# A change to a kernel

A Trainium2 kernel in raw Bass. Each change is traced through the code before it is run; then its result is given, and at the end why.

## The inputs

From the reference program:

~~~python
kernel_name = 'mk_gnn_resnorm_d4_gnn_r16_0a25a1'
~~~

The reference program's inputs, by name, type and shape:

~~~text
x: float32 [3125, 256]
src: int32 [53125]
dst: int32 [53125]
edge_type_3: int32 [53125]
edge_type_8: int32 [53125]
edge_weight: float32 [53125]
node_type_4: int32 [3125]
L0_gnn_W: float32 [256, 256]
L0_gnn_M: float32 [256, 256]
L1_gnn_W0: float32 [256, 256]
L1_gnn_al0: float32 [4, 64]
L1_gnn_ar0: float32 [4, 64]
L1_gnn_b0: float32 [256]
L1_gnn_W1: float32 [256, 256]
L1_gnn_al1: float32 [4, 64]
L1_gnn_ar1: float32 [4, 64]
L1_gnn_b1: float32 [256]
L2_gnn_W_Q: float32 [3, 4, 8, 32, 32]
L2_gnn_W_K: float32 [3, 4, 8, 32, 32]
L2_gnn_W_V: float32 [3, 4, 8, 32, 32]
L2_gnn_W_E: float32 [3, 3, 8, 32, 32]
L2_gnn_mu: float32 [3, 8, 3]
L2_gnn_Wo: float32 [3, 256, 256]
L2_gnn_bo: float32 [3, 256]
L2_gnn_ln1_g: float32 [3, 256]
L2_gnn_ln1_b: float32 [3, 256]
L2_gnn_ln2_g: float32 [3, 256]
L2_gnn_ln2_b: float32 [3, 256]
L2_gnn_w1: float32 [3, 256, 1024]
L2_gnn_b1: float32 [3, 1024]
L2_gnn_w2: float32 [3, 1024, 256]
L2_gnn_b2: float32 [3, 256]
L2_gnn_out_g: float32 [256]
L2_gnn_out_b: float32 [256]
L3_gnn_weight: float32 [8, 8192]
~~~

## The kernel

This version passes the check below. Parts that the changes do not touch are left out, as marked.

~~~python
from collections import namedtuple
from contextlib import ExitStack, contextmanager
import numpy as np
import concourse.bass as bass
from concourse import mybir
F32 = mybir.dt.float32
BF16 = mybir.dt.bfloat16
I32 = mybir.dt.int32
ALU = mybir.AluOpType
ACT = mybir.ActivationFunctionType
AX = mybir.AxisListType
P = 128
N = 3125
D = 256
# ... lines 15 to 49 left out
class Link:
    def __init__(self, eng, sem, idle=None):
        self.idle = idle
        self.eng, self.sem, self.base, self.n, self.i, self.per = eng, sem, 0, 0, None, 0
    def do(self, ins):
        ins.then_inc(self.sem, 1)
        self.n += 1
        return self.n
    def wait(self, at=None):
        v = self.base + (self.n if at is None else at)
        self.eng.wait_ge(self.sem, v if self.i is None else self.i * self.per + v)
# ... lines 61 to 74 left out
def build(nc, io):
    out = io["out"]
# ... lines 77 to 104 left out
    H = keep("H", [P, T, D])
# ... lines 106 to 108 left out
    def stage():
        with nc.cleanup_on_exit():
            with ExitStack() as st:
                class S:
# ... lines 113 to 116 left out
                    def sem(self, name):
                        return nc.alloc_semaphore(nc.make_name(name, True))
# ... lines 119 to 126 left out
    def bc(ap, axis, n):
# ... lines 128 to 130 left out
        return v.to_broadcast(shape)
    with stage() as s:
        s_c, s_z, s_i = s.sem("c"), s.sem("z"), s.sem("i")
# ... lines 134 to 153 left out
    with ExitStack() as sorting:
# ... lines 155 to 159 left out
        with stage() as s:
# ... lines 161 to 166 left out
            s_in, s_p, s_r, s_v, s_t, s_pad, s_fill, s_d, s_si = (s.sem(n) for n in ("in", "p", "r", "v", "t", "pad", "fill", "d", "si"))
            most, whole = (RG - 1) * RP * EP, (EJ - 1) * EP
            with nc.Block() as blk:
                @blk.scalar
                def _(e):
                    e.wait_ge(s_fill, 2)
                    for to, name in ((rows_i[:, 2, :], "edge_type_3"), (rows_i[:, 3, :], "edge_type_8"), (rows[:, F_W, :], "edge_weight")):
                        e.dma_start(to[:, 0:(RG - 1) * EP].rearrange("p (g e) -> p g e", g=RG - 1),
                                    io[name][0:most].rearrange("(g p e) -> p g e", g=RG - 1, p=RP)).then_inc(s_in, 16)
                        e.dma_start(to[0:RP - 1, (RG - 1) * EP:RG * EP],
                                    io[name][most:whole].rearrange("(p e) -> p e", p=RP - 1)).then_inc(s_in, 16)
                        e.dma_start(to[RP - 1:RP, (RG - 1) * EP:(RG - 1) * EP + LASTCOL],
                                    io[name][whole:E].unsqueeze(0)).then_inc(s_in, 16)
                    e.wait_ge(s_in, 240)
                    e.dma_start(X[:, 0:T - 1, :], io["x"][0:(T - 1) * P, :].rearrange("(t p) d -> p t d", p=P)
                                ).then_inc(s_d, 16)
                    e.dma_start(X[0:TAIL, T - 1, :], io["x"][(T - 1) * P:N, :]).then_inc(s_d, 16)
                    e.wait_ge(s_d, 32)
                @blk.sync
                def _(e):
                    def load(to, name):
                        e.dma_start(to[:, 0:(RG - 1) * EP].rearrange("p (g e) -> p g e", g=RG - 1),
                                    io[name][0:most].rearrange("(g p e) -> p g e", g=RG - 1, p=RP)).then_inc(s_in, 16)
                        e.dma_start(to[0:RP - 1, (RG - 1) * EP:RG * EP],
                                    io[name][most:whole].rearrange("(p e) -> p e", p=RP - 1)).then_inc(s_in, 16)
                        e.dma_start(to[RP - 1:RP, (RG - 1) * EP:(RG - 1) * EP + LASTCOL],
                                    io[name][whole:E].unsqueeze(0)).then_inc(s_in, 16)
# ... lines 194 to 245 left out
        with stage() as s:
            oh = s.sb("oh", [EP, 2, SORT_J, P], BF16)
            pc = [s.ps(f"pc{k}", [P, 512]) for k in range(2)]
            s_o, s_m, s_e = (s.sem(n) for n in ("o", "m", "e"))
            with nc.Block() as blk:
# ... lines 251 to 260 left out
                def _(e):
                    def step(u, par, i):
                        e.wait_ge(s_o, u + 1)
                        e.wait_ge(s_e, u + 1)
# ... lines 265 to 271 left out
                def _(e):
                    e.sem_inc(s_e, 2)
                    def step(u, par, i):
                        e.wait_ge(s_m, u + 3)
                        nc.scalar.copy(pref[:, :, bass.ds(u * SORT_J + 1, SORT_J)],
                                       pc[par][:, 0:SORT_J * T].rearrange("p (j t) -> p t j", t=T)).then_inc(s_e, 1)
                    steps(e, NSORT, step)
        with stage() as s:
# ... lines 280 to 301 left out
            s_vp, s_up, s_tp, s_mp, s_pr, s_qt, s_qm = (s.sem(n) for n in ("vp", "up", "tp", "mp", "pr", "qt", "qm"))
            s_qp, s_qn, s_ts, s_kt = (s.sem(n) for n in ("qp", "qn", "ts", "kt"))
# ... lines 304 to 324 left out
            py = s.ps("py", [P, 512])
# ... lines 326 to 328 left out
            s_tri, s_o, s_t, s_a, s_l, s_v, s_f, s_r, s_go, s_out = (
                s.sem(n) for n in ("tri", "o", "t", "a", "l", "v", "f", "r", "go", "out"))
            s_w, s_xt, s_xe, s_py, s_pw, s_ey, s_ew, s_ti, s_tz, s_tr, s_tt, s_ab = (
                s.sem(n) for n in ("w", "xt", "xe", "py", "pw", "ey", "ew", "ti", "tz", "tr", "tt", "ab"))
            s_d = [s.sem("d0"), s.sem("d1")]
            s_yo = [s.sem("yo0"), s.sem("yo1")]
            with nc.Block() as blk:
                @blk.sync
                def _(e):
                    def load(u):
# ... lines 339 to 341 left out
                        e.dma_start(drow[:, u % 2, :, :].rearrange("p j e -> p (j e)")[:, 0:n],
                                    io["dst"][u * SORT_J * EP:u * SORT_J * EP + n].unsqueeze(0)
                                    .to_broadcast([EP, n])).then_inc(s_d[u % 2], 16)
# ... lines 345 to 349 left out
                    e.dma_start(W[:, 0, :, :], io["L0_gnn_W"].rearrange("(h p) m -> p h m", p=P)).then_inc(s_w, 16)
                    e.dma_start(W[:, 1, :, :], io["L0_gnn_M"].rearrange("(h p) m -> p h m", p=P)).then_inc(s_w, 16)
                    e.wait_ge(s_tz, 1)
                    e.dma_start(ty_i[0:T - 1, :], io["node_type_4"][0:(T - 1) * P].rearrange("(t p) -> t p", p=P)).then_inc(s_ti, 16)
                    e.dma_start(ty_i[T - 1:T, 0:TAIL], io["node_type_4"][(T - 1) * P:N].unsqueeze(0)).then_inc(s_ti, 16)
# ... lines 355 to 429 left out
                def _(e):
                    def rows(t):
                        e.wait_ge(s_pw, t + 1)
                        nc.scalar.copy(H[:, t, :] if t < T else beyond_h[:, :], pw[:, 0:D]).then_inc(s_ew, 1)
# ... lines 434 to 471 left out
                def _(e):
# ... lines 473 to 491 left out
                    for u in range(NSORT):
# ... lines 493 to 541 left out
                        e.wait_ge(s_d[u % 2], u // 2 * 16 + 16)
# ... lines 543 to 601 left out
    def attend(Qs, heads, row, at_k, idx, table, scratch, lay, plus=None):
# ... lines 603 to 616 left out
        with stage() as s:
            if dots:
                ring = s.sb("ring", [P, NEAR, (RW + 1) * W8])
                far = H[:, :, :].rearrange("p t d -> p (t d)")[:, 0:(WC - NEAR) * (RW + 1) * W8].rearrange("p (c x) -> p c x", c=WC - NEAR)
# ... lines 621 to 625 left out
            else:
                ring = s.sb("ring", [P, RW, WC, row])
# ... lines 628 to 645 left out
            if plus is not None:
                bb = s.sb("bb", [P, D])
                s_bb = s.sem("bb")
# ... lines 649 to 654 left out
            (s_go, s_oh, s_ev, s_q, s_mul, s_red, s_T1, s_Gm, s_eg, s_T5, s_fac, s_fc, s_ex, s_m, s_pp,
             s_acc, s_d, s_ma, s_ab, s_ac, s_max) = (s.sem(n) for n in (
                 "go", "oh", "ev", "q", "mul", "red", "T1", "Gm", "eg", "T5", "fac", "fc", "ex", "m", "pp",
                 "acc", "d", "ma", "ab", "ac", "max"))
            s_mp, s_df, s_gr = s.sem("mp"), s.sem("df"), s.sem("gr")
            s_g = [[s.sem(f"g{b}{q}") for q in range(NQ)] for b in range(RW)]
            s_lo = [s.sem(f"lo{k}") for k in range(LOB)]
            with nc.Block() as blk:
                @blk.sync
                def _(e):
                    if plus is not None:
                        e.dma_start(bb[:, :], plus[1].unsqueeze(0).to_broadcast([P, D])).then_inc(s_bb, 16)
                    for k in range(2 * nw - (NQ - quads(nw - 1)) // 2):
                        if k >= LOB:
                            e.wait_ge(s_q, NP // 2 * (k - LOB + 1))
                        e.dma_start(oht[:, k % LOB, :], lo_row[:, k * NHALF:(k + 1) * NHALF].to_broadcast([P, NHALF])
                                    ).then_inc(s_lo[k % LOB], 16)
                @blk.gpsimd
                def _(e):
                    for w in range(nw):
                        for q in range(quads(w)):
                            if dots and w >= RW - 1:
                                e.wait_ge(s_pp, (w + 3 - RW) * NU + QU * (q + 1))
                            elif w >= RW:
# ... lines 679 to 683 left out
                            for c in range(4 * q, 4 * q + 4):
                                nc.gpsimd.indirect_dma_start(
                                    out=one(w, c, 0, row), out_offset=None, in_=table,
# ... lines 687 to 689 left out
                def _(e):
# ... lines 691 to 740 left out
                    def agg(w, n):
# ... lines 742 to 747 left out
                        elif n % QU == 0:
# ... lines 749 to 758 left out
                    for r in range(nw + 2):
                        for kind, p in order_t:
                            if kind == "l" and r + 1 < nw:
                                tn = tiles(r + 1)
                            elif kind == "Q" and 0 < r < nw and p < quads(r):
                                qrows(r, tl, p)
                            elif kind == "h" and 0 < r < nw:
                                qhalf(r, tl, p)
                            elif kind == "n" and r + 1 < nw:
                                qhalf(r + 1, tn, p)
                            elif kind == "G" and r >= 2:
# ... lines 770 to 772 left out
                            elif kind == "C" and 0 < r <= nw:
# ... lines 774 to 835 left out
                def _(e):
                    C, M = Link(e, s_d), Link(e, s_ma)
# ... lines 838 to 871 left out
                    def residual(t):
                        if t == 0:
                            e.wait_ge(s_bb, 16)
                        nc.vector.tensor_tensor(H[:, t, :], plus[0][:, t, :], bb[:, :], ALU.add)
# ... lines 876 to 934 left out
                    for r in range(nw + 2):
                        b = r - 2
                        for kind, p in order_v:
                            if kind == "s" and r < nw:
                                dot(r, p)
                            elif kind == "R" and r < nw:
                                red(r, p)
                            elif kind == "L" and r < nw:
                                leaky(r)
                            elif kind == "B" and r < T:
                                residual(r)
                            elif kind == "D" and 0 < r <= nw:
                                (D1, D2, D3)[p - 1](r - 1)
                            elif kind == "W" and b >= 0 and p < quads(b):
                                weigh(b, 4 * p, 4 * p + (2 if dots and p == NQ - 1 else 4)).then_inc(s_m, 1)
                            elif kind == "P" and b >= 1:
                                add(b - 1, tl, p)
                            elif kind == "t" and b >= 0:
                                tl = tiles(b)
                                rescale(b, tl)
                            elif kind == "A" and b >= 0 and p < count(b):
# ... lines 956 to 962 left out
    def sum_edges(idx, table, lo_s, tile_, w_s=None, sort=None):
        with stage() as s:
# ... lines 965 to 968 left out
            s_oh, s_p, s_v, s_ab, s_rl, s_go = (s.sem(n) for n in ("oh", "p", "v", "ab", "rl", "go"))
            if sort:
# ... lines 971 to 989 left out
                (s_in, s_ip, s_t, s_tp, s_w, s_gr, s_pv, s_y, s_yp, s_r, s_l, s_b, s_lo, s_lop, s_src, s_los, s_h, s_ld, s_lp, s_kt,
                 s_pn, s_x, s_xp) = (s.sem(n) for n in (
# ... lines 992 to 999 left out
            s_g = [[s.sem(f"g{b}{k}") for k in range(BP)] for b in range(RB)]
# ... lines 1001 to 1003 left out
            with nc.Block() as blk:
# ... lines 1005 to 1054 left out
                def _(e):
                    if sort:
# ... lines 1057 to 1081 left out
                        for nw, parts, at in ((NWS, part_s, 0), (NW, part_p, part_s)):
                            e.wait_ge(s_l, 2 if at else 1)
                            for k in range(parts):
                                n = min(LW, nw - LW * k)
                                nc.tensor.matmul(pp[(at + k) % 8][:, 0:n * 2 * LH], ones_r[:, :],
                                                 row_l[:, LW * k:LW * k + n, :, :].rearrange("o w h e -> o (w h e)"), start=True, stop=True
                                                 ).then_inc(s_b, 1)
# ... lines 1089 to 1101 left out
                def _(e):
                    if sort:
                        nc.scalar.copy(acc[:, :, 0:D], H[:, :, :]).then_inc(s_h, 1)
# ... lines 1105 to 1136 left out
                def _(e):
                    if sort:
# ... lines 1139 to 1186 left out
                        def spread(a, nw, parts, at):
                            for k in range(parts):
                                n = min(LW, nw - LW * k)
                                e.wait_ge(s_b, at + k + 1)
# ... lines 1191 to 1226 left out
    KT = 5
    assert T % KT == 0 and NSORT == T + 1
    mv = keep("mv", [P, T, 2])
    WZ = D + 2 * HD
    def z_stage(first, name, Qs):
        src = X if first else H
        ok = lambda t: 0 <= t < T
        with stage() as s:
# ... lines 1235 to 1240 left out
            s_o = [s.sem(f"o{k}") for k in range(3)]
# ... lines 1242 to 1250 left out
            (s_w, s_ww, s_v, s_va, s_sq, s_rs, s_x, s_t, s_xe, s_m, s_z, s_er, s_y, s_z0, s_ez) = (s.sem(n) for n in (
                "w", "ww", "v", "va", "sq", "rs", "x", "t", "xe", "m", "z", "er", "y", "z0", "ez"))
            with nc.Block() as blk:
                @blk.sync
                def _(e):
                    e.dma_start(W[:, :, 0:D], io["L1_gnn_W" + name].rearrange("(h p) m -> p h m", p=P)).then_inc(s_w, 16)
                    for j, a in enumerate(("al", "ar")):
                        e.dma_start(ab[:, j, :], io["L1_gnn_" + a + name].rearrange("h d -> (h d)").unsqueeze(0).to_broadcast([P, D])
# ... lines 1259 to 1265 left out
                def _(e):
                    for t in range(T):
                        e.wait_ge(s_va if first else s_y, t + 1)
# ... lines 1269 to 1291 left out
                def _(e):
                    for u in range(-1, T + 4):
                        if first and ok(u):
                            e.wait_ge(s_va, u + 1)
# ... lines 1296 to 1316 left out
                def _(e):
# ... lines 1318 to 1321 left out
                    for u in range(-1, T + 2):
                        if first:
                            if ok(u):
                                L.step(nc.vector.scalar_tensor_tensor(X[:, u, :], acc[:, u, 0:D], 0.0, X[:, u, :], ALU.max, ALU.add))
                                L.step(nc.vector.bn_stats(st[:, u % 2, :], X[:, u, :]))
                                nc.vector.bn_aggr(mv[:, u, :], st[:, u % 2, :]).then_inc(s_va, 1)
                            t = u - 1
                            if ok(t):
# ... lines 1330 to 1332 left out
                                e.wait_ge(s_va, t + 1)
                                nc.vector.tensor_scalar(X[:, t, :], X[:, t, :], mv[:, t, 0:1], rs[:, t:t + 1],
                                                        ALU.subtract, ALU.mult).then_inc(s_x, 1)
                        else:
                            t = u + 1
                            if ok(t):
                                for h in range(4):
                                    c = slice(h * D // 4, (h + 1) * D // 4)
                                    last = nc.vector.scalar_tensor_tensor(Y[:, t % 3, c], acc[:, t, c], r[:, t, h:h + 1], H[:, t, c],
                                                                          ALU.mult, ALU.add)
                                last.then_inc(s_y, 1)
                            if ok(u):
                                e.wait_ge(s_ez, u + 1)
                                L.step(nc.vector.tensor_scalar(Y[:, u % 3, :], Y[:, u % 3, :], 0.0, None, ALU.max))
                                nc.vector.scalar_tensor_tensor(H[:, u, :], Z[:, u % 3, :], -1.0, Y[:, u % 3, :], ALU.add, ALU.add
# ... lines 1348 to 1361 left out
    def gnn1(src_i, lay):
        for first, name, plus in ((True, "0", (X, io["L1_gnn_b0"])), (False, "1", (H, io["L1_gnn_b1"]))):
# ... lines 1364 to 1370 left out
    HALFS = range(2)
    NR = 8
    FB = 4 * D // P
    HBANKS = [range(0, 3), range(3, 6), range(6, 8)]
    def dense_stage(l, nxt, Qs=None, idx8_i=None, w_s=None, lay=None, lo_s=None, tile_=None):
        front, end = l is not None, nxt is None
        with stage() as s:
            steps_ = range(-1 if front else -2, T + 11)
            ok = lambda t: 0 <= t < T
            tail = [s.ps(f"tail{k}", [P, 512]) for k in range(4)]
            s_v, s_xm, s_f, s_xt, s_gm, s_kv, s_q, s_h, s_z, s_q0 = (s.sem(n) for n in (
                "v", "xm", "f", "xt", "gm", "kv", "q", "h", "z", "q0"))
            s_sq = s.sem("sq")
            if front:
                w1 = s.sb("w1", [P, 2, 4 * D])
                w2 = s.sb("w2", [P, FB, D])
                Wo = s.sb("Wo", [P, 2, D])
                b1 = s.sb("b1", [P, FB])
                rows = s.sb("rows", [P, 8, D])
                bo, b2, g1, c1, g2, c2, og, ob = (rows[:, k, :] for k in range(8))
                r = s.sb("r", [P, T, HD])
                xa = s.sb("xa", [P, 2, D])
                xc = s.sb("xc", [P, 2, D])
                hT = s.sb("hT", [P, 2, FB, P])
                R1 = s.sb("R1", [P, 4, D])
                st = s.sb("st", [P, 4, 6])
                mva = s.sb("mva", [P, 2, 4, 2])
                rs = s.sb("rs", [P, 2, 4])
                pac = s.ps("pac", [P, 512])
# ... lines 1400 to 1410 stand in the diff
                r = s.sb("r", [P, T, HD])
                Y = s.sb("Y", [P, 3, D])
                Z = s.sb("Z", [P, 3, D])
                st = s.sb("st", [P, 2, 6])
                s_kx, s_y, s_z0, s_ez, s_va, s_kt = (s.sem(n) for n in ("kx", "y", "z0", "ez", "va", "kt"))
            if not end:
                W = s.sb("W", [P, HD, KW])
                WK = s.sb("WK", [P, HD, HW])
                WKT = s.sb("WKT", [HW, HD, P])
                WE = s.sb("WE", [HW, NE, HD, HW])
                mus = s.sb("mus", [P, HD, NE])
                q1 = s.sb("q1", [P, D])
                room = (X[:, :, :].rearrange("p t d -> p (t d)") if front else s.sb("room", [P, 26 * D])[:, :])
                xm = room[:, 0:8 * D].rearrange("p (b h m x) -> p b h m x", b=2, h=HD, m=NT)
                xT = room[:, 8 * D:16 * D].rearrange("p (b h n) -> p b h n", b=2, h=HD)
                kv = room[:, 16 * D:26 * D].rearrange("p (b c h x) -> p b c h x", b=2, h=HD, x=HW)
                s_wp, s_wq, s_mu, s_t, s_e2, s_m2, s_wt = (s.sem(n) for n in ("wp", "wq", "mu", "t", "e2", "m2", "wt"))
                s_o = [s.sem("o0"), s.sem("o1")]
                pt, po = tail[0], tail[1:4]
            else:
                NHS = 5
                W3 = s.sb("W3", [P, 2, NR, P])
                hs = s.sb("hs", [P, NHS, NR, D])
                xx = s.sb("xx", [P, 2, D])
                s_kx, s_w3, s_x, s_x3, s_y, s_fx, s_xx, s_g3, s_cd, s_ca = (
                    s.sem(n) for n in ("kx", "w3", "x", "x3", "y", "fx", "xx", "g3", "cd", "ca"))
                s_kt = s.sem("kt")
                s_ho = [s.sem(f"ho{k}") for k in range(NHS)]
                pt, p3 = tail[0], tail[1:4]
            def kinds(u):
                k = [n for n, d in enumerate((1, 5, 6, 7) if end else (1, 5)) if ok(u - d)]
                return (k[0], k[-1] + 1) if k else (0, 0)
            if front:
                n_va, n_sq = {}, {}
                c = d = 0
                for u in steps_:
                    k0, k1 = kinds(u)
                    c, d = c + k1 - k0, d + (k1 > k0)
                    n_va[u], n_sq[u] = c, d
            with nc.Block() as blk:
                @blk.sync
                def _(e):
                    row = lambda name: io["L2_gnn_" + name][l:l + 1, :]
                    def back(k):
# ... lines 1455 to 1468 stand in the diff
                            e.dma_start(rows[:, k, :], row(name).to_broadcast([P, D])).then_inc(s_g2, 16)
                        for k in range(2, T // KT):
                            back(k)
                        for k, name in ((6, "out_g"), (7, "out_b")):
                            if end:
                                e.dma_start(rows[:, k, :], io["L2_gnn_" + name].unsqueeze(0).to_broadcast([P, D])).then_inc(s_g2, 16)
                    if not end:
                        for t in range(NT) if not front else ():
                            e.dma_start(WK[t * HW:(t + 1) * HW, :, :],
                                        io["L2_gnn_W_K"][nxt, t, :, :, :].rearrange("h d x -> d h x")).then_inc(s_wp, 16)
                        for t in range(NE) if not front else ():
                            e.dma_start(WE[:, t, :, :], io["L2_gnn_W_E"][nxt, t, :, :, :].rearrange("h d x -> d h x")
                                        ).then_inc(s_wp, 16)
                        e.dma_start(mus[:, :, :].rearrange("p h t -> p (h t)"),
                                    io["L2_gnn_mu"][nxt:nxt + 1, :, :].rearrange("o h t -> o (h t)").to_broadcast([P, HD * NE])
                                    ).then_inc(s_mu, 16)
                        for t in range(NT):
                            for name, a in (("W_Q", 0), ("W_V", HW)):
                                e.dma_start(W[t * HW:(t + 1) * HW, :, a:a + HW],
                                            io["L2_gnn_" + name][nxt, t, :, :, :].rearrange("h d x -> d h x")).then_inc(s_wq, 16)
                    else:
                        e.dma_start(X[:, 0:T, :].rearrange("p t d -> p (t d)"), keep_x).then_inc(s_kx, 16)
                        e.dma_start(idx8_i[:, :], keep_i8).then_inc(s_kx, 16)
                        e.dma_start(w_s[:, :], keep_w).then_inc(s_kx, 16)
                        e.dma_start(lo_s[:, :], keep_lo).then_inc(s_kt, 16)
                        e.dma_start(tile_[:, :], keep_ts).then_inc(s_kt, 16)
                        e.wait_ge(s_z, 1)
                        for c in range(4):
                            for h in HALFS:
                                a = io["L3_gnn_weight"].rearrange("r (b i o) -> b i r o", b=HD, i=HW)[4 * h + c]
# ... lines 1499 to 1504 left out
                    for t in range(T):
                        if not front and t % 5 == 0:
                            e.wait_ge(s_h, t + 5)
                            e.dma_start(keep_x[:, t * D:(t + 5) * D], H[:, t:t + 5, :].rearrange("p t d -> p (t d)")).then_inc(s_kx, 16)
                        if not end:
# ... lines 1510 to 1515 left out
                            if front and t % KT == KT - 1:
                                e.wait_ge(s_h, t + 1)
                                e.dma_start(keep_h[:, (t + 1 - KT) * D:(t + 1) * D],
                                            H[:, t + 1 - KT:t + 1, :].rearrange("p t d -> p (t d)")).then_inc(s_kh, 16)
                        else:
                            e.wait_ge(s_cd, 2 * t + 2)
                            e.wait_ge(s_ca, 2 * t + 2)
                            e.dma_start(tab_h.rearrange("(r t p) d -> p r t d", r=NR, p=P)[:, :, t, :], hs[:, t % NHS, :, :]
                                        ).then_inc(s_ho[t % NHS], 16)
                    if not end:
                        e.wait_ge(s_o[0], 32 * ((T + 1) // 2))
                        e.wait_ge(s_o[1], 32 * (T // 2))
                        if not front:
                            e.wait_ge(s_kx, 16 * (T // 5))
                            e.wait_ge(s_kt, 64)
                        else:
                            e.wait_ge(s_kh, 16 * (T // KT))
                    else:
                        e.wait_ge(s_kt, 32)
                        for k in range(NHS):
                            e.wait_ge(s_ho[k], 16 * (T // NHS))
                @blk.gpsimd
                def _(e):
                    if end:
                        nc.gpsimd.memset(W3[:, :, :, :], 0.0).then_inc(s_z, 1)
                    for u in steps_:
                        if front and ok(u + 1):
# ... lines 1543 to 1549 stand in the diff
                        if not end and ok(t):
                            e.wait_ge(s_xa if front else s_y, t + 1)
                            nc.gpsimd.memset(acc[:, t, :], 0.0)
                        t = u - 8
                        if end and ok(t):
                            e.wait_ge(s_x, t + 1)
                            nc.gpsimd.tensor_copy(acc[:, t, 0:D], X[:, t, :])
                        t = u - 1
# ... lines 1558 to 1564 stand in the diff
                        t = u - 5
                        if not end and ok(t):
                            e.wait_ge(s_h, t + 1)
                            if t >= 2:
                                e.wait_ge(s_f, 2 * t - 2)
                            nc.gpsimd.tensor_tensor(
                                xm[:, t % 2, :, :, :], bc(H[:, t, :].rearrange("p (h x) -> p h x", h=HD), 2, NT),
                                bc(bc(masks[:, t, :], 1, HD), 3, HW), ALU.mult).then_inc(s_xm, 1)
                @blk.tensor
                def _(e):
                    def A(t):
                        e.wait_ge(s_n, t + 1)
                        if ok(t - 3):
                            e.wait_ge(s_xc, t - 2)
                        elif t >= 1:
                            e.wait_ge(s_xa, t)
                        for h in HALFS:
                            last = nc.tensor.transpose(pac[:, h * P:(h + 1) * P], acc[:, t, h * P:(h + 1) * P], ident[:, :])
                        last.then_inc(s_ta, 1)
                    def B(t):
                        if t == 0:
                            e.wait_ge(s_wo, 16)
                        e.wait_ge(s_xa, t + 1)
                        if ok(t - 4):
                            e.wait_ge(s_pe, t - 3)
                        elif t >= 1:
                            e.wait_ge(s_pb, t)
                        for h in HALFS:
                            last = nc.tensor.matmul(pbe[:, 0:D], xa[:, t % 2, h * P:(h + 1) * P], Wo[:, h, :],
                                                    start=(h == 0), stop=(h == 1))
                        last.then_inc(s_b, 1)
                    def C(t):
                        e.wait_ge(s_l1, t + 1)
                        if ok(t + 2):
                            e.wait_ge(s_xa, t + 3)
                        else:
                            e.wait_ge(s_xc, t)
                        for h in HALFS:
# ... lines 1603 to 1610 stand in the diff
                        for f in range(4):
                            for h in HALFS:
                                fb = 4 * g + f
                                last = nc.tensor.matmul(ph[g][:, f * P:(f + 1) * P], w1[:, h, fb * P:(fb + 1) * P],
                                                        xc[:, t % 2, h * P:(h + 1) * P], start=(h == 0), stop=(h == 1))
                        last.then_inc(s_d, 1)
                    def E_(t):
                        if t == 0:
                            e.wait_ge(s_w2, 16)
                        e.wait_ge(s_ge, 2 * t + 2)
                        if ok(t + 3):
                            e.wait_ge(s_pb, t + 4)
                        else:
                            e.wait_ge(s_pe, t)
                        for f in range(FB):
                            last = nc.tensor.matmul(pbe[:, 0:D], hT[:, t % 2, f, :], w2[:, f, :],
                                                    start=(f == 0), stop=(f == FB - 1))
                        last.then_inc(s_e, 1)
                    def F_(t, k):
                        e.wait_ge(s_xm, t + 1)
                        if 2 * t + k >= 1:
                            e.wait_ge(s_xt, 2 * t + k)
                        for j in range(4):
                            last = nc.tensor.transpose(pt[:, j * P:(j + 1) * P],
                                                       xm[:, t % 2, 4 * k + j, :, :].rearrange("p m x -> p (m x)"), ident[:, :])
# ... lines 1636 to 1648 left out
                    def FX(t):
# ... lines 1650 to 1652 left out
                        for h in HALFS:
# ... lines 1654 to 1712 left out
                def _(e):
                    if front and not end:
                        for t in range(NT):
                            e.dma_start(WK[t * HW:(t + 1) * HW, :, :],
                                        io["L2_gnn_W_K"][nxt, t, :, :, :].rearrange("h d x -> d h x")).then_inc(s_wp, 16)
                        for t in range(NE):
                            e.dma_start(WE[:, t, :, :], io["L2_gnn_W_E"][nxt, t, :, :, :].rearrange("h d x -> d h x")
                                        ).then_inc(s_wp, 16)
                    def EA(t):
                        e.wait_ge(s_ta, t + 1)
                        if t >= 2:
                            e.wait_ge(s_b, t - 1)
                        nc.scalar.copy(xa[:, t % 2, :], pac[:, 0:D]).then_inc(s_xa, 1)
                    def SQ(u):
                        k0, k1 = kinds(u)
                        if k1 > k0:
                            e.wait_ge(s_va, n_va[u])
                            if u - 2 in n_sq and n_sq[u - 2]:
                                e.wait_ge(s_rc, n_sq[u - 2])
                            nc.scalar.activation(rs[:, u % 2, k0:k1], mva[:, u % 2, k0:k1, 1], ACT.Sqrt, bias=eps_c[:, :]
                                                 ).then_inc(s_sq, 1)
                    def GE(t, g):
                        e.wait_ge(s_d, 2 * t + g + 1)
                        if t >= 2:
                            e.wait_ge(s_e, t - 1)
                        for f in range(4):
                            last = nc.scalar.activation(hT[:, t % 2, 4 * g + f, :], ph[g][:, f * P:(f + 1) * P], ACT.Gelu,
                                                        bias=b1[:, 4 * g + f:4 * g + f + 1])
                        last.then_inc(s_ge, 1)
                    def EC(t):
                        e.wait_ge(s_tc, t + 1)
                        if t >= 2:
                            e.wait_ge(s_d, 2 * t - 2)
                        nc.scalar.copy(xc[:, t % 2, :], pac[:, 0:D]).then_inc(s_xc, 1)
# ... lines 1747 to 1766 left out
                    def H3(t, c):
                        e.wait_ge(s_g3, 4 * t + c + 1)
                        if t >= NHS:
                            e.wait_ge(s_ho[t % NHS], 16 * (t // NHS))
                        h, j = c // 2, c % 2
                        nc.scalar.copy(hs[:, t % NHS, 4 * j:4 * j + 4, h * P:(h + 1) * P],
                                       p3[(4 * t + c) % 3][:, :].rearrange("p (r x) -> p r x", r=4)).then_inc(s_ca, 1)
                    for u in steps_:
                        t = u + 1
                        if not front and ok(t):
                            e.wait_ge(s_y, t + 1)
                            nc.scalar.activation(Z[:, t % 3, :], Y[:, t % 3, :], ACT.Relu, scale=-1.0).then_inc(s_z0, 1)
                            e.wait_ge(s_z0, t + 1)
                            nc.scalar.activation(Z[:, t % 3, :], Z[:, t % 3, :], ACT.Exp, scale=-1.0).then_inc(s_ez, 1)
                        if not front and ok(u) and u % 5 == 4:
                            e.wait_ge(s_va, u + 1)
                            nc.scalar.activation(rs0[:, u - 4:u + 1], mv[:, u - 4:u + 1, 1], ACT.Sqrt, bias=eps_c[:, :]
                                                 ).then_inc(s_sq, 1)
                        if not end and u == 3:
                            for k in range(2):
                                e.wait_ge(s_t, k + 1)
                                nc.scalar.copy(WKT[:, 4 * k:4 * k + 4, :].rearrange("p j x -> p (j x)"), tail[k][0:HW, :]
                                               ).then_inc(s_e2, 1)
                        if front:
                            if ok(u):
# ... lines 1792 to 1798 stand in the diff
                            EF(u - 6, 0)
                        if end and ok(u - 9):
                            H3(u - 9, 1)
                        if front:
                            if ok(u - 3):
                                GE(u - 3, 1)
                            if ok(u - 2):
                                EC(u - 2)
                        if not end and ok(u - 6):
                            EF(u - 6, 1)
                        if end and ok(u - 8):
                            EX(u - 8)
                        if not end and ok(u - 7):
                            KV(u - 7)
                        if end and ok(u - 9):
                            H3(u - 9, 3)
                @blk.vector
                def _(e):
                    L = Link(e, s_v)
                    def N(t):
                        nc.vector.tensor_tensor(acc[:, t, 0:D].rearrange("p (h x) -> p h x", h=HD),
                                                acc[:, t, 0:D].rearrange("p (h x) -> p h x", h=HD),
                                                bc(r[:, t, :], 2, HW), ALU.mult).then_inc(s_n, 1)
                    def QR(t):
                        e.wait_ge(s_q0, t + 1)
# ... lines 1824 to 1841 left out
                    for u in steps_:
# ... lines 1843 to 1853 left out
                        if front:
                            tb, te, t3, t4, par = u - 1, u - 5, u - 6, u - 7, u % 2
                            k0, k1 = kinds(u)
                            if ok(te):
                                e.wait_ge(s_e, te + 1)
                                e.wait_ge(s_r1, te + 1)
                                nc.vector.tensor_tensor(H[:, te, :], pbe[:, 0:D], R1[:, te % 4, :], ALU.add).then_inc(s_pe, 1)
                            if ok(tb):
                                e.wait_ge(s_b, tb + 1)
                                e.wait_ge(s_hb, tb + 1)
                                nc.vector.tensor_tensor(H[:, tb, :], pbe[:, 0:D], H[:, tb, :], ALU.add).then_inc(s_pb, 1)
                            if end and ok(t3):
                                L.do(nc.vector.bn_stats(st[:, 2, :], H[:, t3, :]))
# ... lines 1867 to 1870 left out
                            if ok(te):
                                e.wait_ge(s_pe, te + 1)
                                L.do(nc.vector.bn_stats(st[:, 1, :], H[:, te, :]))
                            if ok(tb):
                                e.wait_ge(s_pb, tb + 1)
                                L.do(nc.vector.bn_stats(st[:, 0, :], H[:, tb, :]))
                            if k1 > k0:
                                L.wait()
                                for k in reversed(range(k0, k1)):
                                    nc.vector.bn_aggr(mva[:, par, k, :], st[:, k, :]).then_inc(s_va, 1)
                        if not front:
                            t = u + 1
                            if ok(t):
                                for h in range(4):
                                    c = slice(h * D // 4, (h + 1) * D // 4)
                                    last = nc.vector.scalar_tensor_tensor(Y[:, t % 3, c], acc[:, t, c], r[:, t, h:h + 1], H[:, t, c],
                                                                          ALU.mult, ALU.add)
                                last.then_inc(s_y, 1)
                            if ok(u):
                                e.wait_ge(s_ez, u + 1)
                                L.step(nc.vector.scalar_tensor_tensor(Y[:, u % 3, :], Y[:, u % 3, :], 0.0, Z[:, u % 3, :],
                                                                      ALU.max, ALU.add))
                                L.step(nc.vector.scalar_tensor_tensor(X[:, u, :], Y[:, u % 3, :], -1.0, X[:, u, :],
                                                                      ALU.add, ALU.add))
                                L.step(nc.vector.bn_stats(st[:, u % 2, :], X[:, u, :]))
                                nc.vector.bn_aggr(mv[:, u, :], st[:, u % 2, :]).then_inc(s_va, 1)
                            if u >= 5 and u % 5 == 0 and u <= T:
                                e.wait_ge(s_sq, u // 5)
                                e.wait_ge(s_va, u)
                                L.step(nc.vector.reciprocal(rs0[:, u - 5:u], rs0[:, u - 5:u]))
                                for t in range(u - 5, u):
                                    nc.vector.tensor_scalar(H[:, t, :], X[:, t, :], mv[:, t, 0:1], rs0[:, t:t + 1],
                                                            ALU.subtract, ALU.mult).then_inc(s_h, 1)
                        if not end and ok(u - 8):
                            QR(u - 8)
                        if end and ok(u - 9):
# ... lines 1907 to 1913 stand in the diff
                            nc.vector.reciprocal(rs[:, par, k0:k1], rs[:, par, k0:k1]).then_inc(s_rc, 1)
                            e.wait_ge(s_rc, n_sq[u])
                            e.wait_ge(s_va, n_va[u])
                            def first_half(t, k, g):
                                L.do(nc.vector.scalar_tensor_tensor(H[:, t, :], H[:, t, :], mva[:, par, k, 0:1], g,
                                                                    ALU.subtract, ALU.mult))
                            def second_half(t, k, c):
                                return nc.vector.scalar_tensor_tensor(H[:, t, :], H[:, t, :], rs[:, par, k:k + 1], c,
                                                                      ALU.mult, ALU.add)
                            if ok(tb):
                                first_half(tb, 0, g1)
                            if ok(te):
                                first_half(te, 1, g2)
                            if end and ok(t3):
                                first_half(t3, 2, og)
                            if end and ok(t4):
                                nc.vector.tensor_scalar(X[:, t4, :], X[:, t4, :], mva[:, par, 3, 0:1], rs[:, par, 3:4],
                                                        ALU.subtract, ALU.mult).then_inc(s_x, 1)
                            L.wait()
                            if ok(tb):
                                second_half(tb, 0, c1).then_inc(s_l1, 1)
                            if ok(te):
                                second_half(te, 1, c2).then_inc(s_h, 1)
                            if end and ok(t3):
                                second_half(t3, 2, ob).then_inc(s_y, 1)
# ... lines 1939 to 1941 left out
                                nc.vector.tensor_tensor(X[:, t3, :], X[:, t3, :], H[:, t3, :], ALU.add).then_inc(s_x3, 1)
# ... lines 1943 to 1956 left out
    def gnn3():
# ... lines 1958 to 1964 left out
        with stage() as s:
# ... lines 1966 to 1968 left out
            s_v, s_va, s_sq, s_rs, s_x, s_y, s_o = (s.sem(n) for n in ("v", "va", "sq", "rs", "x", "y", "o"))
            NG = T // KT
            OWN = 2
            with nc.Block() as blk:
                @blk.sync
                def _(e):
                    for g in range(NG):
                        if g < NG - 1:
                            e.wait_ge(s_x, KT * g + KT)
                            e.dma_start(out[g * KT * P:(g + 1) * KT * P, :].rearrange("(t p) d -> p t d", p=P),
                                        X[:, g * KT:(g + 1) * KT, :]).then_inc(s_o, 16)
                        else:
                            e.wait_ge(s_x, T - OWN)
                            e.dma_start(out[g * KT * P:(T - OWN) * P, :].rearrange("(t p) d -> p t d", p=P),
                                        X[:, g * KT:T - OWN, :]).then_inc(s_o, 16)
# ... lines 1984 to 1989 left out
                def _(e):
                    def root(g):
                        e.wait_ge(s_va, KT * g + KT)
                        nc.scalar.activation(rs[:, g * KT:(g + 1) * KT], mv[:, g * KT:(g + 1) * KT, 1], ACT.Sqrt, bias=eps_c[:, :]
                                             ).then_inc(s_sq, 1)
                    def apply(g):
                        e.wait_ge(s_rs, 2 * g + 2)
                        for t in range(g * KT, min((g + 1) * KT, T - OWN)):
# ... lines 1998 to 2005 left out
                def _(e):
                    L = Link(e, s_v)
                    def measure(g):
                        for t in range(g * KT, (g + 1) * KT):
                            L.do(nc.vector.bn_stats(st[:, t, :], acc[:, t, 0:D]))
                        L.wait()
                        for t in range(g * KT, (g + 1) * KT):
                            nc.vector.bn_aggr(mv[:, t, :], st[:, t, :]).then_inc(s_va, 1)
                    def scales(g):
                        c = slice(g * KT, (g + 1) * KT)
                        e.wait_ge(s_sq, g + 1)
                        e.wait_ge(s_va, KT * g + KT)
# ... lines 2018 to 2037 left out
_INS = ["x", "src", "dst", "edge_type_3", "edge_type_8", "edge_weight", "node_type_4", "L0_gnn_W", "L0_gnn_M",
        "L1_gnn_W0", "L1_gnn_al0", "L1_gnn_ar0", "L1_gnn_b0", "L1_gnn_W1", "L1_gnn_al1", "L1_gnn_ar1", "L1_gnn_b1",
        "L2_gnn_W_Q", "L2_gnn_W_K", "L2_gnn_W_V", "L2_gnn_W_E", "L2_gnn_mu", "L2_gnn_Wo", "L2_gnn_bo",
        "L2_gnn_ln1_g", "L2_gnn_ln1_b", "L2_gnn_ln2_g", "L2_gnn_ln2_b", "L2_gnn_w1", "L2_gnn_b1", "L2_gnn_w2",
        "L2_gnn_b2", "L2_gnn_out_g", "L2_gnn_out_b", "L3_gnn_weight"]
def kernel(**inputs):
# ... lines 2044 to 2046 left out
    arrays, io = {}, {}
    for name in _INS:
        a = np.ascontiguousarray(inputs[name])
        arrays[f"in_{name}"] = a
        io[name] = nc.dram_tensor(f"in_{name}", a.shape, mybir.dt.from_np(a.dtype), kind="ExternalInput").ap()
    io["out"] = nc.dram_tensor("out_0", (N, D), F32, kind="ExternalOutput").ap()
    build(nc, io)
    r = _run(nc, [arrays], core_ids=[0])
    return r.results[0]["out_0"]
~~~

## The check

Each version is built for the chip and then run in the instruction-level simulator with its race detector on. The run must end, and the outputs must be finite and agree with the reference within bounds. A version can fail by a data race, a semaphore race, a deadlock, NaN or inf, wrong values, a read of memory that it has not written, or a refusal by the build. The simulator fills memory that was never written with NaN and refuses most reads of bytes that still belong to an earlier tile.

## Change 1, to the kernel above

~~~diff
--- before.py
+++ after.py
@@ -1400,11 +1400,12 @@
                 pbe = s.ps("pbe", [P, 512])
                 ph = [s.ps(f"ph{k}", [P, 512]) for k in range(2)]
                 NG = 4 if end else 2
-                s_bo, s_g2, s_kh = s.sem("bo"), s.sem("g2"), s.sem("kh")
+                s_h0, s_bo, s_b2, s_g2, s_kh = s.sem("h0"), s.sem("bo"), s.sem("b2"), s.sem("g2"), s.sem("kh")
+                s_w1 = [s.sem("w1a"), s.sem("w1b")]
                 s_hl = [s.sem(f"hl{k}") for k in range(T // KT)]
                 was = keep_x if l == 0 else keep_h
-                (s_wo, s_gb, s_w1, s_w2, s_n, s_ta, s_xa, s_b, s_hb, s_pb, s_va, s_rc, s_l1, s_r1, s_tc, s_xc, s_d, s_ge, s_e,
-                 s_pe) = (s.sem(n) for n in ("wo", "gb", "w1", "w2", "n", "ta", "xa", "b", "hb", "pb", "va", "rc", "l1", "r1",
+                (s_wo, s_gb, s_w2, s_n, s_ta, s_xa, s_b, s_hb, s_pb, s_va, s_rc, s_l1, s_r1, s_tc, s_xc, s_d, s_ge, s_e,
+                 s_pe) = (s.sem(n) for n in ("wo", "gb", "w2", "n", "ta", "xa", "b", "hb", "pb", "va", "rc", "l1", "r1",
                                              "tc", "xc", "d", "ge", "e", "pe"))
             else:
                 rs0 = s.sb("rs0", [P, T])
@@ -1455,14 +1456,20 @@
                         e.dma_start(H[:, k * KT:(k + 1) * KT, :].rearrange("p t d -> p (t d)"), was[:, k * KT * D:(k + 1) * KT * D]
                                     ).then_inc(s_hl[k], 16)
                     if front:
+                        e.dma_start(Wo[:, :, :], io["L2_gnn_Wo"][l, :, :].rearrange("(h p) m -> p h m", p=P)).then_inc(s_wo, 16)
                         e.dma_start(bo, row("bo").to_broadcast([P, D])).then_inc(s_bo, 16)
-                        back(0)
-                        e.dma_start(Wo[:, :, :], io["L2_gnn_Wo"][l, :, :].rearrange("(h p) m -> p h m", p=P)).then_inc(s_wo, 16)
-                        for k, name in ((2, "ln1_g"), (3, "ln1_b"), (1, "b2")):
+                        e.dma_start(H[:, 0, :], was[:, 0:D]).then_inc(s_h0, 16)
+                        for k, name in ((2, "ln1_g"), (3, "ln1_b")):
                             e.dma_start(rows[:, k, :], row(name).to_broadcast([P, D])).then_inc(s_gb, 16)
-                        e.dma_start(w1[:, :, :], io["L2_gnn_w1"][l, :, :].rearrange("(h p) m -> p h m", p=P)).then_inc(s_w1, 16)
                         with nc.allow_non_contiguous_dma(reason="1024 words"):
-                            e.dma_start(b1[:, :], row("b1").rearrange("o (f p) -> p (o f)", p=P)).then_inc(s_w1, 16)
+                            e.dma_start(b1[:, :], row("b1").rearrange("o (f p) -> p (o f)", p=P)).then_inc(s_w1[0], 16)
+                        for g in HALFS:
+                            e.dma_start(w1[:, :, g * 2 * D:(g + 1) * 2 * D],
+                                        io["L2_gnn_w1"][l, :, g * 2 * D:(g + 1) * 2 * D].rearrange("(h p) m -> p h m", p=P)
+                                        ).then_inc(s_w1[g], 16)
+                            if g == 0:
+                                e.dma_start(H[:, 1:KT, :].rearrange("p t d -> p (t d)"), was[:, D:KT * D]).then_inc(s_hl[0], 16)
+                        e.dma_start(b2, row("b2").to_broadcast([P, D])).then_inc(s_b2, 16)
                         back(1)
                         e.dma_start(w2[:, :, :], io["L2_gnn_w2"][l, :, :].rearrange("(f p) m -> p f m", p=P)).then_inc(s_w2, 16)
                         for k, name in ((4, "ln2_g"), (5, "ln2_b")):
@@ -1543,7 +1550,11 @@
                             t = u + 1
                             if t == 0:
                                 e.wait_ge(s_bo, 16)
-                            if t % KT == 0:
+                            if t == 0:
+                                e.wait_ge(s_h0, 16)
+                            if t == 1:
+                                e.wait_ge(s_hl[0], 16)
+                            elif t and t % KT == 0:
                                 e.wait_ge(s_hl[t // KT], 16)
                             nc.gpsimd.tensor_tensor(H[:, t, :], H[:, t, :], bo, ALU.add).then_inc(s_hb, 1)
                         t = u - 2
@@ -1558,7 +1569,7 @@
                         if front and ok(t):
                             e.wait_ge(s_l1, t + 1)
                             if t == 0:
-                                e.wait_ge(s_gb, 48)
+                                e.wait_ge(s_b2, 16)
                             if t >= 4:
                                 e.wait_ge(s_pe, t - 3)
                             nc.gpsimd.tensor_tensor(R1[:, t % 4, :], H[:, t, :], b2, ALU.add).then_inc(s_r1, 1)
@@ -1603,8 +1614,8 @@
                             last = nc.tensor.transpose(pac[:, h * P:(h + 1) * P], H[:, t, h * P:(h + 1) * P], ident[:, :])
                         last.then_inc(s_tc, 1)
                     def D_(t, g):
-                        if t == 0 and g == 0:
-                            e.wait_ge(s_w1, 32)
+                        if t == 0:
+                            e.wait_ge(s_w1[g], 16 if g else 32)
                         e.wait_ge(s_xc, t + 1)
                         if t >= 1:
                             e.wait_ge(s_ge, 2 * t - 1 + g)
@@ -1792,7 +1803,7 @@
                                 EA(u)
                             if ok(u - 3):
                                 if u == 3:
-                                    e.wait_ge(s_w1, 32)
+                                    e.wait_ge(s_w1[0], 32)
                                 GE(u - 3, 0)
                             SQ(u)
                         if not end and ok(u - 6):
@@ -1907,7 +1918,7 @@
                             H3(u - 9, 0)
                         if front and k1 > k0:
                             if u == 1:
-                                e.wait_ge(s_gb, 48)
+                                e.wait_ge(s_gb, 32)
                             if u == 5:
                                 e.wait_ge(s_g2, 16 * NG)
                             e.wait_ge(s_sq, n_sq[u])
~~~

### Trace

1. The diff, hunk by hunk.
 - Semaphores: adds `s_h0`, `s_b2` and the list `s_w1 = [w1a, w1b]`; drops the single `s_w1` from the unpacking.
 - Sync queue: `Wo` goes first, then `bo`. `H[:, 0, :]` loads on `s_h0`, and rows 2 and 3 on `s_gb`. `b1` goes to `s_w1[0]`. `w1` splits into two column halves, with `H[:, 1:KT, :]` loaded between them on `s_hl[0]`. `b2` goes to `s_b2`. `back(0)` goes.
 - GpSimd bias add: waits `s_h0` at t = 0, `s_hl[0]` at t = 1, and the old wait at t = 5, 10, 15, 20.
 - GpSimd R1: `s_b2` 16 in place of `s_gb` 48.
 - TensorE `D_`: at t = 0, `s_w1[0]` 32 for g = 0 and `s_w1[1]` 16 for g = 1.
 - ScalarE at u = 3: `s_w1[0]` 32.
 - VectorE at u = 1: `s_gb` 32 in place of 48.
 No PSUM bank or SBUF tensor is added.

2. Names. The unpacking listed `"wo", "gb", "w1", "w2", ...` against `s_wo, s_gb, s_w1, s_w2, ...`; one entry leaves each side at the same position, so both fall from 20 to 19. Left: wo gb w2 n ta xa b hb pb va rc l1 r1 tc xc d ge e pe. Right: the same, in the same order. The first line has five targets and five calls: h0, bo, b2, g2, kh. `make_name(name, True)` names each semaphore, and `"w1a"`, `"w1b"` differ from the buffer name `"w1"`. The stage gains three semaphores; the Trainium skill's overview gives 256 per core. The printed lists of a front stage come to roughly 50 to 60, so three more are far from the limit.

3. Does every printed use of the old `s_w1` follow the change into a list? The old uses were two increments (`w1`, `b1`) and two waits (`D_`, ScalarE at u = 3). All four are rewritten with an index. A bare `s_w1` in an unseen line is not shown; none appears in the printed text.

4. `w1` extents. With D = 256, g = 0 loads columns 0..511 and g = 1 loads 512..1023 of a `[P, 2, 1024]` tile. The destination slice is `[128, 2, 512]`. The source `io["L2_gnn_w1"][l, :, g*512:(g+1)*512]` is `[256, 512]`, and `"(h p) m -> p h m"` with p = 128 gives `[128, 2, 512]`. The shapes match, the last dim is contiguous and the partition is dim 0, so all columns 0..1023 are written exactly once.

5. `w1` readers. `w1[:, h, fb * P:(fb + 1) * P]` with `fb = 4 * g + f`: g = 0 reads columns 0..511, g = 1 reads 512..1023. Is the half read by `D_(0, 1)` covered? `e.wait_ge(s_w1[g], 16 if g else 32)` runs for both g at t = 0. `s_w1[1]` receives exactly one 16, so 16 means landed. `s_w1[0]` receives 16 from `b1` and 16 from half 0, so 32 is its final total and needs both. The Trainium skill's DMA page warns that two DMAs in flight on one semaphore make a partial count ambiguous; here the wait is for the full sum, so no mixture can meet it early. For t = 1 up to 24 the same engine has already passed both waits.

6. `b1` on ScalarE. `GE` reads `b1[:, 4*g+f]`, and `GE(0, 0)` is first called at u = 3, right after `e.wait_ge(s_w1[0], 32)`. That sum needs the `b1` load. `GE(0, 1)` comes later in the same trip of the same queue and reads `b1` columns 4..7, delivered by that same DMA. `GE` touches no `w1`, so it has no need of `s_w1[1]`.

7. `H`, first chunk. The split gives `H[:, 0, :]` from `was[:, 0:D]`, both `[128, 256]`, and `H[:, 1:5, :]` flattened to `[128, 1024]` from `was[:, 256:1280]`, also 1024 wide. Together they equal the removed `back(0)`, whose range is `was[:, 0:1280]`. `back(1)` stays, and `for k in range(2, T // KT)` with T = 25 covers 2, 3, 4.

8. Waits on `H` by hand, GpSimd, `t = u + 1`, u from -1.
 - t = 0: `s_bo` 16, `s_h0` 16, then the second `if` chain: t is not 1, and `elif t and ...` is false at t = 0. It reads and writes only `H[:, 0, :]`, already landed.
 - t = 1: `s_hl[0]` 16; the four-tile DMA has landed, so t = 2, 3, 4 are covered without further waits.
 - t = 5: `s_hl[1]`; t = 20: `s_hl[4]`; t = 24: none, covered.
 Could the in-place add on tile 0 collide with the DMA still writing tiles 1..4? The bytes are disjoint along the free dim.

9. Other engines reading `H` tiles 0..4. The residual add on VectorE waits `e.wait_ge(s_hb, tb + 1)`, and for tb = 1 that needs two GpSimd adds, the second after `s_hl[0]`. Later readers, such as `R1` and the `C` transpose, wait on `s_l1`, which follows `s_pb`. So arrival of both pieces passes along `s_hb`.

10. `keep_h` when `was` is `keep_h` and the stage writes it back. Sync writes chunk 0 after `e.wait_ge(s_h, 5)`. `s_h` 5 follows the second norm of tiles 0..4, hence their `s_hb`, hence both `s_h0` and `s_hl[0]`. The read of DRAM chunk 0 is complete before it is rewritten.

11. `b2`. Its row is `rows[:, 1, :]`, loaded on `s_b2` alone. The printed reader is the `R1` add on GpSimd, which at t = 0 waits `s_b2` 16, its full total. Does VectorE, now waiting `s_gb` 32, read `b2`? At u = 1 it uses `g1` and `c1`, rows 2 and 3, whose two loads sum to exactly 32. A left-at-48 wait would hang; both old 48 waits are changed.

12. `Wo` and `bo` only change places. `B(0)` waits `s_wo` 16 and GpSimd waits `s_bo` 16, each with one DMA behind it. The front preamble of sync, as printed, contains no wait, so no new order can block it. Each new semaphore is also waited to its full total by some engine, so no new DMA remains unobserved at the end of the stage.

13. Weighing. Totals match waits for `s_w1[0]` (32), `s_w1[1]` (16), `s_gb` (32), `s_b2`, `s_h0` and `s_hl[0]` (16 each). The riskiest new access is the add on `H[:, 1, :]`, no longer covered at t = 0; `if t == 1: e.wait_ge(s_hl[0], 16)` closes it. The second `w1` half is closed by the per-g wait in `D_`. No fault was found, so the forecast is a pass.

Verdict before the run: it passes the check (chance of passing: 95 in 100).

### Result

The version passed the check. It also gave the right result on a Trainium2 chip.

## Why change 1 passed

A near version failed with a semaphore race:

~~~text
SemaphoreRace: SP (I-62665) increments semaphore 117:hl0_62616 from 16 to 32 and is not ordered after Pool (I-62776)'s wait for it >= 16, which can be met by SP (I-62660) (incremented it to 16) and also by this update: on hardware the wait may pass after either.
~~~

From that version to this one:

~~~diff
--- before.py
+++ after.py
@@ -1401,5 +1401,5 @@
                 ph = [s.ps(f"ph{k}", [P, 512]) for k in range(2)]
                 NG = 4 if end else 2
-                s_bo, s_b2, s_g2, s_kh = s.sem("bo"), s.sem("b2"), s.sem("g2"), s.sem("kh")
+                s_h0, s_bo, s_b2, s_g2, s_kh = s.sem("h0"), s.sem("bo"), s.sem("b2"), s.sem("g2"), s.sem("kh")
                 s_w1 = [s.sem("w1a"), s.sem("w1b")]
                 s_hl = [s.sem(f"hl{k}") for k in range(T // KT)]
@@ -1459,5 +1459,5 @@
                         e.dma_start(Wo[:, :, :], io["L2_gnn_Wo"][l, :, :].rearrange("(h p) m -> p h m", p=P)).then_inc(s_wo, 16)
                         e.dma_start(bo, row("bo").to_broadcast([P, D])).then_inc(s_bo, 16)
-                        e.dma_start(H[:, 0, :], was[:, 0:D]).then_inc(s_hl[0], 16)
+                        e.dma_start(H[:, 0, :], was[:, 0:D]).then_inc(s_h0, 16)
                         for k, name in ((2, "ln1_g"), (3, "ln1_b")):
                             e.dma_start(rows[:, k, :], row(name).to_broadcast([P, D])).then_inc(s_gb, 16)
@@ -1551,7 +1551,9 @@
                             if t == 0:
                                 e.wait_ge(s_bo, 16)
+                            if t == 0:
+                                e.wait_ge(s_h0, 16)
                             if t == 1:
-                                e.wait_ge(s_hl[0], 32)
-                            elif t % KT == 0:
+                                e.wait_ge(s_hl[0], 16)
+                            elif t and t % KT == 0:
                                 e.wait_ge(s_hl[t // KT], 16)
                             nc.gpsimd.tensor_tensor(H[:, t, :], H[:, t, :], bo, ALU.add).then_inc(s_hb, 1)
~~~

The easiest place to break was the split load of `H` tiles 0 to 4. GpSimd adds `bo` to tile 0 early, while the DMA for tiles 1 to 4 may still be in flight. Here tile 0 has its own semaphore: `was[:, 0:D]` raises `s_h0`, waited by `e.wait_ge(s_h0, 16)` at t = 0. The other load raises `s_hl[0]`, waited at t = 1. Each wait asks for the only 16 its semaphore gets, and `elif t and t % KT == 0` skips `s_hl[0]` at t = 0.

The near version put both loads on `s_hl[0]`. At t = 0 its `elif t % KT == 0` waited for 16 of a final 32. The message names that wait (I-62776) and the two SP increments, I-62660 to 16 and I-62665 to 32: the second is ordered neither after the wait nor after the first, so it might meet it. The rule comes from the message, and the Trainium skill's DMA page agrees: two DMAs in flight on one semaphore let increments of the later fill the count of the earlier, so a wait for the earlier alone needs one semaphore per in-flight slot.

`s_w1[0]` and `s_gb` also carry two DMAs each, but their waits ask for the full 32. `b2` left the `s_gb` sum, and both 48 waits changed accordingly.

The trace in hindsight. Steps 7 and 8 decided it: the split covers columns 0 to 1279 of `was`, and the t = 0 wait is on a semaphore with a single 16. Step 5 applied the partial-count rule to `s_w1[0]`, where the wait is for 32 of 32. Recounted: 19 names on each side of the unpacking, five in the first line, and 51 to 58 printed semaphores against the stated 50 to 60. Step 3 left open a bare `s_w1` in a left-out line; the pass settles that none breaks the build. Step 13 ranked tile 1's wait as riskiest; the near run shows the tile 0 wait was as delicate, and step 8 had closed it.

To carry over. When one DMA load is split so that its first piece can be used sooner, check that the early wait is on a semaphore only that piece raises, or, on a shared DMA semaphore, asks for the full sum, unless every increment the wait does not count is ordered after the wait or after the increments it counts.
